# A change to a kernel

A Trainium2 kernel in raw Bass. Each change is traced through the code before it is run; then its result is given, and at the end why.

## The inputs

From the reference program:

~~~python
kernel_name = 'mk_seq_postln_d2_jaxref_r8_37ae21'
~~~

The reference program's inputs, by name, type and shape:

~~~text
L0_attn_x: float32 [4, 1024, 128]
L0_attn_t: float32 [512, 128]
L0_ffn_w_shared_in: float32 [128, 256]
L0_ffn_w_shared_out: float32 [128, 128]
L0_ffn_w1_shared: float32 [128, 256]
L0_ffn_w2: float32 [8, 128, 128]
L0_ffn_w_gate: float32 [128, 8]
L0_ffn_gate_bias: float32 [8]
L1_attn_phazor: float32 [128, 2]
L1_attn_phazor_init: float32 [128, 2]
L1_attn_last_conv_re: float32 [128]
L1_attn_last_conv_im: float32 [128]
L1_ffn_w_shared_in: float32 [128, 256]
L1_ffn_w_shared_out: float32 [128, 128]
L1_ffn_w1_shared: float32 [128, 256]
L1_ffn_w2: float32 [8, 128, 128]
L1_ffn_w_gate: float32 [128, 8]
L1_ffn_gate_bias: float32 [8]
~~~

## The kernel

This version passes the check below. Parts that the changes do not touch are left out, as marked.

~~~python
import numpy as np
import concourse.bass as bass
from concourse import mybir
from contextlib import ExitStack
F32 = mybir.dt.float32
ALU = mybir.AluOpType
ACT = mybir.ActivationFunctionType
AX = mybir.AxisListType
ADD, SUB, MUL = ALU.add, ALU.subtract, ALU.mult
P = 128
BATCH, TIME = 4, 1024
TAPS = 512
CHUNKS = TIME // P
WIDE = BATCH * P
HALF = WIDE // 2
GROUP = 512
TILES = GROUP // P
EXPERTS = 8
HALF_EXPERTS = EXPERTS // 2
EPS = 1e-5
# ... lines 21 to 23 left out
ROOT = float(np.sqrt(3.0) / 2)
ROOT_P = float(1.0 / np.sqrt(P))
GROUPS = 2 * BATCH
UNITS = 2 * GROUPS
ROUTES = 2 * BATCH
NT = 2 * TILES
LAST = UNITS - 1
PARTS = 2
PART_AT = [0, TILES - 1, TILES]
LOGITS = NT * EXPERTS
STRIP = 32
# ... lines 35 to 38 left out
def forward_matrices():
    m = np.zeros((BLOCKS, 4, P, P))
    n2, k2 = np.arange(P)[:, None], np.arange(P)[None, :]
    q_scale = {1: -1, 2: -ROOT, 3: -1, 4: -ROOT, 5: -1}
    for k1 in range(1, 6):
        angle = -2 * np.pi * (k1 + 12 * k2) * n2 / FFT
        c, s, q = np.cos(angle), np.sin(angle), q_scale[k1]
        m[k1] = c, -q * s, s, q * c
    j = np.arange(64)[None, :]
    at0, at6 = -2 * np.pi * 12 * j * n2 / FFT, -2 * np.pi * (6 + 12 * j) * n2 / FFT
    c0, s0, c6, s6 = np.cos(at0), np.sin(at0), np.cos(at6), np.sin(at6)
    s0[:, 0] = np.cos(np.pi * n2[:, 0])
    m[0] = np.hstack([c0, s0]), np.hstack([s0, c0]), np.hstack([c6, s6]), np.hstack([s6, c6])
    return m.astype(np.float32)
def inverse_matrices():
    m = np.zeros((BLOCKS, 4, P, P))
    n2, k2 = np.arange(P)[None, :], np.arange(P)[:, None]
    s_scale = {1: 1, 2: ROOT, 3: -1, 4: ROOT, 5: 1}
    for k1 in range(1, 6):
        angle = 2 * np.pi * (k1 + 12 * k2) * n2 / FFT
        c, s, q = np.cos(angle) * 2 / FFT, np.sin(angle) * 2 / FFT, s_scale[k1]
        m[k1] = c, -s, -s * q, -c * q
    j = np.arange(64)[:, None]
    at0, at6 = 2 * np.pi * 12 * j * n2 / FFT, 2 * np.pi * (6 + 12 * j) * n2 / FFT
    c0, s0, c6, s6 = (f(at) * 2 / FFT for at in (at0, at6) for f in (np.cos, np.sin))
    m[0] = np.vstack([c0, -c0]), np.vstack([-s0, -s0]), np.vstack([c6, -c6]), np.vstack([-s6, -s6])
    m[0, 0, 0] /= 2
    m[0, 0, 64] = np.cos(np.pi * n2[0]) / FFT
    return m.astype(np.float32)
LOADED = 14
FWD_PARTS = [(0, 4), (4, 8), (8, LOADED)]
FWD_SLOT = {3: (0, 1, 1, 14), 1: (2, 3, 3, 15), 5: (4, 5, 5, 16), 2: (6, 17, 7, 18), 4: (8, 19, 9, 20), 0: (10, 11, 12, 13)}
INV_SLOT = {3: (0, 1, 14, 0), 1: (2, 3, 3, 15), 5: (4, 5, 5, 16), 2: (6, 7, 17, 18), 4: (8, 9, 19, 20), 0: (10, 11, 12, 13)}
def loaded(matrices, slots):
    m = np.zeros((P, LOADED, P), np.float32)
# ... lines 74 to 78 left out
def constants():
    return {
        "fwd": loaded(forward_matrices(), FWD_SLOT),
        "inv": loaded(inverse_matrices(), INV_SLOT),
        "ident": np.eye(P, dtype=np.float32),
        "rank": np.tile(np.arange(EXPERTS, 0, -1, dtype=np.float32), (P, 1, 1)),
# ... lines 85 to 97 left out
X_PARTS = [(0, 4), (4, 7), (7, 8)]
# ... lines 99 to 102 left out
SUMMED = [2, 4]
# ... lines 104 to 112 left out
BANKS = [5, 3]
# ... lines 114 to 119 left out
def channel_turns():
    order = [(1, 0), (1, 1), (1, 2), (1, 3)]
    for n in range(UNITS):
        for k in NEXT_TURN.get(n, ()):
            order.append((1, k))
        if 0 <= n - 2 < GROUPS:
            order.append((2, n - 2))
        if 0 <= n - 4 < GROUPS:
# ... lines 128 to 132 left out
def build(nc, d, out):
    ctx = ExitStack()
    with ctx:
        def sb(name, shape, dt=F32):
            return ctx.enter_context(nc.sbuf_tensor(name, shape, dt))
        def sem(name):
            return ctx.enter_context(nc.semaphore(name))
# ... lines 140 to 144 left out
        def home(n, first=0, count=TILES):
            return y_at(n % GROUPS // 2, n % 2 * TILES + first, count)
# ... lines 147 to 151 left out
        def tile_at(half, at, other=None):
            area = (first, second)[half][:, 0:10240].rearrange("p (i c) -> p i c", c=HALF)
            return area[:, at] if other is None else area[:, at:other + 1:other - at]
        flat = [blocks(a[:, 0:10240], 40, HALF) for a in (first, second)]
        u = [[[f[2 * k + i] for i in range(2)] for k in range(BLOCKS)] for f in flat]
        FWD_AT = {name: 12 + i for i, name in enumerate((
# ... lines 158 to 172 left out
        h_shared = blocks(first[:, 9216:10240], 2, GROUP)
        drive = [blocks(second[:, i * 1024:1024 + i * 1024], 2, GROUP) for i in range(2)]
# ... lines 175 to 178 left out
        hs = (blocks(third[:, 0:3072], 6, GROUP) + blocks(third[:, 6144:8704], 5, GROUP) + blocks(hs_more[:], 2, GROUP)
# ... lines 180 to 182 left out
        UNITY = {1.0: ident[:], -1.0: filt[:, 0], 0.5: filt[:, 1], -0.5: filt[:, 2]}
        w_sin = [sb(f"w_sin{l}", [P, 2 * P]) for l in range(2)]
        w_rin = [sb(f"w_rin{l}", [P, 2 * P]) for l in range(2)]
        w_out = [sb(f"w_out{l}", [P, 1 + EXPERTS, P]) for l in range(2)]
# ... lines 187 to 190 left out
        xT = [sb(f"xT{k}", [P, GROUP]) for k in range(GROUPS)]
# ... lines 192 to 196 left out
        ssq, ve, rs = ([sb(f"{n}{i}", [P, TILES]) for i in range(2)] for n in ("ssq", "ve", "rs"))
# ... lines 198 to 202 left out
        eps = sb("eps", [P, NT])
        half_neg, half_pos = sb("half_neg", [P, NT]), sb("half_pos", [P, 1])
# ... lines 205 to 211 left out
        factor = [xT[GROUPS - 2][:], xT[GROUPS - 1][:]]
        def table_tmp(j):
            return xT[4][:, 0:1 << j], xT[5][:, 0:1 << j]
        ps = [ctx.enter_context(nc.psum_tensor(f"ps{i}", [P, GROUP], F32)) for i in range(8)]
# ... lines 216 to 218 left out
        idle_rows = xT[GROUPS - 1][:, 0:HALF]
        last_y = [ps[4], ps[5]]
# ... lines 221 to 228 left out
        gates = nc.dram_tensor("gates", (ROUTES, 2 * EXPERTS * TILES, P), F32).ap()
        x_loaded = [[sem(f"x_loaded{h}_{n}") for n in range(len(X_PARTS))] for h in range(2)]
        t_loaded, param_loaded = sem("t_loaded"), sem("param_loaded")
        fwd_loaded = [sem(f"fwd_loaded{i}") for i in range(3)]
        fwd_made, inv_made = sem("fwd_made"), sem("inv_made")
        inv_loaded, const_loaded = sem("inv_loaded"), sem("const_loaded")
        weights_loaded = [sem(f"weights_loaded{l}") for l in range(2)]
        set_up, padded, rows_set = sem("set_up"), sem("padded"), sem("rows_set")
        tab_sums, factored = sem("tab_sums"), sem("factored")
        dve_t, fwd_step = sem("dve_t"), [sem(f"fwd_step{h}") for h in range(2)]
        unity_made, sums_done, sums_kept = sem("unity_made"), sem("sums_done"), sem("sums_kept")
        t_block, x_block, t_kept = sem("t_block"), sem("x_block"), sem("t_kept")
        products, spectra, z_block, z_kept = sem("products"), sem("spectra"), sem("z_block"), sem("z_kept")
        dve_inv, pool_inv = [sem(f"dve_inv{h}") for h in range(2)], sem("pool_inv")
        inv_scaled = sem("inv_scaled")
        pool_col, pool_tab, act_tab = sem("pool_col"), sem("pool_tab"), sem("act_tab")
        dve_ln1, pool_ln1 = sem("dve_ln1"), sem("pool_ln1")
        normed1 = [sem(f"normed1_{k}") for k in range(GROUPS)]
        mean_found, centred = sem("mean_found"), sem("centred")
        ch_ready, ch_copied = sem("ch_ready"), sem("ch_copied")
        logits_done, logits_kept, logits_turned = sem("logits_done"), sem("logits_kept"), sem("logits_turned")
        dve_gate, exp_done = sem("dve_gate"), sem("exp_done")
        gate_turned, gate_copied = sem("gate_turned"), sem("gate_copied")
        gate_written = [sem(f"gate_written{i}") for i in range(2)]
        spread_done = [[sem(f"spread_done{i}_{part}") for part in range(2)] for i in range(2)]
# ... lines 254 to 259 stand in the diff
        stored = sem("stored")
        out_dram = out.rearrange("b (g n p) c -> p b g n c", p=P, g=2)
        def load_x(engine, half, part):
            lo, hi = X_PARTS[part]
            target = xy[:, half, lo:hi].rearrange("p n c -> p (n c)")
            if part == 2:
                target = tile_at(half, FWD_AT["x3"])
            source = d["L0_attn_x"][:, half, lo:hi].rearrange("p n c -> p (n c)")
            engine.dma_start(target, source).then_inc(x_loaded[half][part], 16)
        def load_fwd(engine, part):
            lo, hi = FWD_PARTS[part]
            engine.dma_start(fwd[:, lo:hi], d["fwd"][:, lo:hi]).then_inc(fwd_loaded[part], 16)
        T_KEPT = 2 * (BLOCKS - 1) + 1
        def spectra_after(half, i):
            return 2 * ((BLOCKS - 1) * half + i + 1)
        def x_turn(n):
            return CH_TURN[(1, n) if n < GROUPS else (3, n - GROUPS)] + 1
        SMALL_STEPS = 2 + 4 * (DOUBLINGS - 1) + 6 * SMALL_TABLES
        TABLES = DOUBLINGS - SMALL_TABLES
        block = ctx.enter_context(nc.Block())
        @block.sync
        def _(sp):
            sp.dma_start(t_in, d["L0_attn_t"]).then_inc(t_loaded, 16)
# ... lines 283 to 292 left out
            for l in range(2):
# ... lines 294 to 296 left out
                sp.dma_start(w_out[l][:, 0], d[name + "w_shared_out"]).then_inc(weights_loaded[l], 16)
                sp.dma_start(w_out[l][:, 1:], d[name + "w2"].rearrange("e h c -> h e c")).then_inc(weights_loaded[l], 16)
# ... lines 299 to 303 left out
            def write_gates(r):
                sp.wait_ge(gate_copied, r + 1)
                batches = ROUTES_OF[r]
                target = gates[batches[0]:batches[-1] + 1].rearrange("r a c -> (r a) c")
                sp.dma_start(target, gateT[r % 2][0:len(batches) * NT * EXPERTS]).then_inc(gate_written[r % 2], 16)
            def spread_part(n, r, g, part):
                first_row = (2 * g + part) * HALF_EXPERTS * TILES
                rows = gates[r, first_row:first_row + HALF_EXPERTS * TILES].rearrange("a c -> (a c)")
                target = wbc[n % 2][:, part * HALF_EXPERTS:(part + 1) * HALF_EXPERTS]
                sp.dma_start(target.rearrange("p e c -> p (e c)"), rows.partition_broadcast(P)).then_inc(
# ... lines 314 to 324 left out
            def store(n):
                sp.wait_ge(normed, n + 1)
                b, g = (n - GROUPS) // 2, n % 2
                sp.dma_start(out_dram[:, b, g], home(n)).then_inc(stored, 16)
# ... lines 329 to 332 left out
            for n in range(UNITS):
# ... lines 334 to 339 left out
                if n - 1 >= GROUPS:
                    store(n - 1)
            sp.wait_ge(normed, LAST + 1)
            sp.dma_start(out_dram[:, BATCH - 1, 1, 0:PART_AT[1]], home(LAST, 0, PART_AT[1])).then_inc(stored, 16)
            sp.wait_ge(stored, 16 * (GROUPS - 1 + PARTS))
        @block.tensor
        def _(pe):
            mm = nc.tensor.matmul
            def filter_block(i):
# ... lines 349 to 352 left out
                for o in range(2):
                    for q in range(2):
                        if k == 0:
                            last_ = mm(t_ps[i % 2][:, (2 * o + q) * P:(2 * o + q + 1) * P], fwd[:, FWD_SLOT[0][2 * q + o], :],
                                       t_u[:, 0, q, :], start=True, stop=True)
                        else:
                            last_ = mm(t_ps[i % 2][:, o * P:(o + 1) * P], fwd[:, FWD_SLOT[k][2 * o + q], :], t_u[:, k, q, :],
                                       start=(q == 0), stop=(q == 1))
                last_.then_inc(t_block, 1)
# ... lines 362 to 372 left out
            def transform_block(half, kind, i, between=None):
                k, turn = ORDER[i], TURNS[half].index((kind, i))
                bank_free(half, turn)
                if kind == "f":
# ... lines 377 to 380 left out
                    matrices, slots, source, done = fwd, FWD_SLOT[k], u[half][k], x_block
                else:
# ... lines 383 to 386 left out
                    matrices, slots, source, done = inv, INV_SLOT[k], spec[half][k], z_block
                for o in range(2):
                    target = banks[half][turn % BANKS[half]][:, o * HALF:(o + 1) * HALF]
                    if k == 0 and kind == "f":
                        last_ = mm(target, matrices[:, slots[2 * o], :], source[o], start=True, stop=True)
                        continue
                    for q in range(2):
                        rows = prod[i % 2][q][:, o * HALF:(o + 1) * HALF] if k == 0 else source[q]
                        last_ = mm(target, matrices[:, slots[2 * o + q], :], rows, start=(q == 0), stop=(q == 1))
                    if o == 0 and between:
                        between()
                last_.then_inc(done, 1)
            def add_rows(k, between=None):
                for o, terms in enumerate(ROW_SUMS[k]):
                    for n, (name, factor_) in enumerate(terms):
                        rows = xy[:, 1, X_ORDER.index(7)] if name == "x7" else tile_at(1, FWD_AT[name])
                        last_ = mm(ps[SUMMED.index(k)][:, o * HALF:(o + 1) * HALF], UNITY[factor_], rows,
# ... lines 404 to 406 left out
                last_.then_inc(sums_done, 1)
            def channels(norm, k):
# ... lines 409 to 411 left out
                elif norm == 2:
                    pe.wait_ge(normed, k + 1)
                else:
                    pe.wait_ge(normed3, k + 1)
                if turn:
                    pe.wait_ge(ch_copied, turn)
                for t in range(TILES):
                    last_ = nc.tensor.transpose(to_ch[:, t * P:(t + 1) * P], home(k, t, 1).rearrange("p t c -> p (t c)"), ident[:])
                last_.then_inc(ch_ready, 1)
            def tokens3(m):
                pe.wait_ge(subbed, m + 1)
                if m:
                    pe.wait_ge(normed3, m)
                for t in range(TILES):
                    last_ = nc.tensor.transpose(to_tok3[:, t * P:(t + 1) * P], zT[m % 2][:, t * P:(t + 1) * P], ident[:])
                last_.then_inc(z_ready, 1)
            def logits(r):
# ... lines 429 to 434 left out
                for j in range(STRIPS):
                    x = xT[2 * (r % BATCH) + j // 2]
                    last_ = mm(r_strips[STRIP * j:STRIP * (j + 1)], w_gate[l][:],
                               x[:, j % 2 * STRIP_TOKENS:(j % 2 + 1) * STRIP_TOKENS], start=True, stop=True)
                last_.then_inc(logits_done, 1)
            def turn_logits(r):
                pe.wait_ge(logits_kept, r + 1)
                for h in range(2):
                    last_ = nc.tensor.transpose(r_turned[r][:, h * P:(h + 1) * P], logit_rows[:, h * P:(h + 1) * P], ident[:])
                last_.then_inc(logits_turned, 1)
# ... lines 445 to 449 left out
            def shared_gate(n):
                l, x = n // GROUPS, xT[n % GROUPS]
# ... lines 452 to 456 left out
                mm(gate_ps[:], w_sin[l][:, 0:P], x[:], start=True, stop=True).then_inc(gate_done, 1)
            def shared_up(n):
                l, x = n // GROUPS, xT[n % GROUPS]
                if n:
                    pe.wait_ge(h_done, 2 * n - 1)
                else:
                    pe.wait_ge(sums_kept, len(SUMMED))
                mm(shared_ps[:], w_sin[l][:, P:2 * P], x[:], start=True, stop=True).then_inc(up_done, 1)
            def hidden_shared(n):
                shared_gate(n)
                shared_up(n)
            def routed_gate(n):
                l, x = n // GROUPS, xT[n % GROUPS]
                pe.wait_ge(silu_done, 2 * n + 1)
                mm(gate_ps[:], w_rin[l][:, 0:P], x[:], start=True, stop=True).then_inc(gate_done, 1)
            def routed_up(n):
                l, x = n // GROUPS, xT[n % GROUPS]
                if n == 0:
                    pe.wait_ge(dve_gate, 4)
                if n == 1:
                    pe.wait_ge(z_kept, 24)
                if n == 2:
                    pe.wait_ge(scaled, EXPERTS)
                if n >= 3:
                    pe.wait_ge(scaled, EXPERTS * n)
                mm(routed_ps(n)[:], w_rin[l][:, P:2 * P], x[:], start=True, stop=True).then_inc(up_done, 1)
            def hidden_routed(n):
                routed_gate(n)
                routed_up(n)
            def tile_rows(target, n, t):
                l, at = n // GROUPS, slice(t * P, (t + 1) * P)
                mm(target[:, at], h_shared[n % 2][:, at], w_out[l][:, 0], start=True, stop=False)
                for e in range(EXPERTS):
                    if t == 0:
                        pe.wait_ge(scaled, EXPERTS * n + e + 1)
                    last_ = mm(target[:, at], hs[(EXPERTS * n + e) % 16][:, at], w_out[l][:, 1 + e], start=False,
                               stop=(e == EXPERTS - 1))
                return last_
            def experts(n, between):
                l = n // GROUPS
                pe.wait_ge(centred, (l + 1) * (1 + EXPERTS))
                if n == 0:
                    pe.wait_ge(z_kept, 24)
                if n >= 2:
                    pe.wait_ge(normed, n - 1)
                if n == 1:
                    pe.wait_ge(z_kept, 24)
                pe.wait_ge(h_done, 2 * n + 1)
                for t in range(TILES):
                    last_ = tile_rows(y_ps[n % 2], n, t)
                    if t == TILES - 1:
                        last_.then_inc(y_ready, 1)
                    for act_between in between.get(t, ()):
                        act_between()
            def last_experts():
                pe.wait_ge(normed, LAST - 1)
                pe.wait_ge(normed3, GROUPS)
                pe.wait_ge(h_done, 2 * LAST + 1)
                for part in range(PARTS):
                    for t in range(PART_AT[part], PART_AT[part + 1]):
                        last_ = tile_rows(last_y[part], LAST, t)
                    last_.then_inc(y_ready, 1)
            def slot(n):
                between = {t: [] for t in range(TILES)}
                if 2 <= n + 1 < UNITS:
                    shared_gate(n + 1)
                    if n - 1 in NEXT_TURN:
                        turn_gates(ROUTE_SLOT[n - 2])
                    shared_up(n + 1)
                if n in NEXT_TURN:
                    batch = ROUTES_OF[ROUTE_SLOT[n - 1]][0]
                    channels(1, NEXT_TURN[n][0])
                    hidden_routed(n + 1)
                    channels(1, NEXT_TURN[n][1])
                    between[0].append(lambda: logits(batch))
                    between[0].append(lambda: channels(2, n - 2))
                    between[0].append(lambda: turn_logits(batch))
                else:
                    if 0 <= n - 2 < GROUPS:
                        channels(2, n - 2)
                    if n - 1 in ROUTE_SLOT:
                        turn_logits(ROUTES_OF[ROUTE_SLOT[n - 1]][0])
                    if 2 <= n + 1 < UNITS:
                        hidden_routed(n + 1)
                if 0 <= n - 3 < GROUPS:
                    between[1].append(lambda: tokens3(n - 3))
                if 0 <= n - 4 < GROUPS:
# ... lines 544 to 551 left out
                if n == LAST:
# ... lines 553 to 555 left out
            def keep_running(count):
                for _ in range(count):
                    mm(to_ch[:, 0:HALF], idle_rows[:, 0:P], idle_rows, start=True, stop=True)
# ... lines 559 to 613 left out
        def _(act):
            run = nc.scalar.activation
            act.dma_start(params[:], d["params"]).then_inc(param_loaded, 16)
            def keep_filter(i):
                k = ORDER[i]
                act.wait_ge(t_block, i + 1)
                if k == 0:
                    run(t_spec[:, 0:4], t_ps[i % 2][:].rearrange("p (a c) -> p a c", a=4), ACT.Copy).then_inc(t_kept, 1)
                    return
                at = 3 * k + 1
                run(t_spec[:, at:at + 2], t_ps[i % 2][:, 0:2 * P].rearrange("p (a c) -> p a c", a=2), ACT.Copy).then_inc(t_kept, 1)
                run(t_spec[:, at + 2], t_ps[i % 2][:, 0:P], ACT.Copy).then_inc(t_kept, 1)
            def make_forward(part):
                act.wait_ge(fwd_loaded[part], 16)
                if part == 0:
                    run(fwd[:, 14:16], fwd[:, 0:3:2], ACT.Copy, scale=-1.0).then_inc(fwd_made, 1)
                if part == 1:
                    run(fwd[:, 16], fwd[:, 4], ACT.Copy, scale=-1.0).then_inc(fwd_made, 1)
                    run(fwd[:, 17], fwd[:, 7], ACT.Copy, scale=ROOT).then_inc(fwd_made, 1)
                    run(fwd[:, 18], fwd[:, 6], ACT.Copy, scale=-ROOT).then_inc(fwd_made, 1)
                if part == 2:
                    run(fwd[:, 19], fwd[:, 9], ACT.Copy, scale=ROOT).then_inc(fwd_made, 1)
                    run(fwd[:, 20], fwd[:, 8], ACT.Copy, scale=-ROOT).then_inc(fwd_made, 1)
            def make_inverse():
                act.wait_ge(inv_loaded, 16)
                run(inv[:, 14], inv[:, 1], ACT.Copy, scale=-1.0).then_inc(inv_made, 1)
                run(inv[:, 15:17], inv[:, 2:5:2], ACT.Copy, scale=-1.0).then_inc(inv_made, 1)
                run(inv[:, 17:20:2], inv[:, 7:10:2], ACT.Copy, scale=ROOT).then_inc(inv_made, 1)
                run(inv[:, 18:21:2], inv[:, 6:9:2], ACT.Copy, scale=-ROOT).then_inc(inv_made, 1)
            def keep_inverse(half, i):
                bank = banks[half][TURNS[half].index(("i", i)) % BANKS[half]]
                act.wait_ge(z_block, 6 * half + i + 1)
                for o in range(2):
                    run(u[half][ORDER[i]][o], bank[:, o * HALF:(o + 1) * HALF], ACT.Copy).then_inc(z_kept, 1)
            def scale_differences():
                act.wait_ge(dve_inv[1], after(INV, "rm"))
                rows = tile_at(1, INV_AT["rm"], INV_AT["sm"])
                run(rows, rows, ACT.Copy, scale=ROOT).then_inc(inv_scaled, 1)
            def halve_sums():
                act.wait_ge(dve_inv[1], after(INV, "m"))
                run(tile_at(1, INV_AT["ph"], INV_AT["mh"]), tile_at(1, INV_AT["p"], INV_AT["m"]), ACT.Copy, scale=0.5).then_inc(
                    inv_scaled, 1)
            def keep_sums(k):
                n = SUMMED.index(k)
                act.wait_ge(sums_done, n + 1)
                run(tile_at(1, 2 * k, 2 * k + 1), ps[n][:].rearrange("p (i c) -> p i c", i=2), ACT.Copy).then_inc(sums_kept, 1)
            def centre_weights(l):
                act.wait_ge(weights_loaded[l], 16 * (5 + STRIPS))
                for e in range(1 + EXPERTS):
                    run(junk[e], w_out[l][:, e], ACT.Copy, scale=-1.0 / P, accum_out=w_mean[l][:, e:e + 1]).then_inc(mean_found, 1)
                for e in range(1 + EXPERTS):
                    act.wait_ge(mean_found, l * (1 + EXPERTS) + e + 1)
                    run(w_out[l][:, e], w_out[l][:, e], ACT.Identity, bias=w_mean[l][:, e:e + 1]).then_inc(centred, 1)
            def normalise1(k):
                b, g = k // 2, k % 2
                act.wait_ge(pool_ln1, (ln1_piece(k) + 1) * 2)
                for t in range(TILES):
                    chunk = g * TILES + t
                    last_ = run(y_chunk(b, chunk), y_chunk(b, chunk), ACT.Identity,
                                bias=sh1[:, b, chunk:chunk + 1], scale=rs1[:, b, chunk:chunk + 1])
                last_.then_inc(normed1[k], 1)
            def copy_channels(norm, k):
                turn = CH_TURN[(norm, k)]
                act.wait_ge(ch_ready, turn + 1)
                if norm == 2:
                    if k >= 4:
                        act.wait_ge(driven, 2 * (k - 3))
                    target = x2T[k % 4]
                else:
                    if norm == 1 and k == 4:
                        act.wait_ge(tab_sums, 2 * TABLES)
                    if norm == 1 and k == GROUPS - 2:
                        act.wait_ge(factored, 4)
                    target = xT[k][:]
                run(target, to_ch[:], ACT.Copy).then_inc(ch_copied, 1)
# ... lines 689 to 702 left out
            def copy_gates(r):
                act.wait_ge(gate_turned, r + 1)
                if r >= 2:
                    act.wait_ge(gate_written[r % 2], 16 * (r // 2))
                rows = len(ROUTES_OF[r]) * NT * EXPERTS
                run(gateT[r % 2][0:rows], r_gateT[0:rows], ACT.Copy).then_inc(gate_copied, 1)
            def tile(n, t):
                return home(n, t, 1).rearrange("p t c -> p (t c)")
            def squares(n):
                act.wait_ge(summed, n + 1)
                if n >= 2:
                    act.wait_ge(pool_ve, n - 1)
                for t in range(TILES):
                    last_ = run(tile(n, t), y_ps[n % 2][:, t * P:(t + 1) * P], ACT.Square, scale=ROOT_P,
                                accum_out=ssq[n % 2][:, t:t + 1])
                last_.then_inc(squared, 1)
            def normalise(n):
                act.wait_ge(pool_rs, n + 1)
                for t in range(TILES):
                    last_ = run(tile(n, t), y_ps[n % 2][:, t * P:(t + 1) * P], ACT.Copy, scale=rs[n % 2][:, t:t + 1])
                last_.then_inc(normed, 1)
            def last_squares(part):
                act.wait_ge(summed, LAST + part + 1)
                if part == 0:
                    act.wait_ge(pool_ve, LAST - 1)
                for t in range(PART_AT[part], PART_AT[part + 1]):
# ... lines 729 to 739 stand in the diff
                    act.wait_ge(pool_rs3, 2 * (m - 1))
                for t in range(TILES):
                    run(tile(m, t), to_tok3[:, t * P:(t + 1) * P], ACT.Copy, scale=-1.0 / P,
                        accum_out=nm3[m % 2][:, t:t + 1]).then_inc(meant3, 1)
                for t in range(TILES):
                    act.wait_ge(meant3, m * TILES + t + 1)
                    last_ = run(tile(m, t), to_tok3[:, t * P:(t + 1) * P], ACT.Square, bias=nm3[m % 2][:, t:t + 1],
                                accum_out=ssq3[m % 2][:, t:t + 1])
                last_.then_inc(squared3, 1)
            def normalise3(m):
                act.wait_ge(pool_rs3, 2 * (m + 1))
                for t in range(TILES):
                    last_ = run(tile(m, t), to_tok3[:, t * P:(t + 1) * P], ACT.Identity,
                                bias=sh3[m % 2][:, t:t + 1], scale=rs3[m % 2][:, t:t + 1])
                last_.then_inc(normed3, 1)
            def table_products(j):
                n, re, im, tmp = 1 << j, powers[:, j, 0:1], powers[:, j, 1:2], table_tmp(j)
                act.wait_ge(pool_tab, SMALL_STEPS)
                if j > SMALL_TABLES:
                    act.wait_ge(tab_sums, 2 * (j - SMALL_TABLES))
                run(cosT[:, n:2 * n], cosT[:, 0:n], ACT.Copy, scale=re).then_inc(act_tab, 1)
                run(tmp[0], sinT[:, 0:n], ACT.Copy, scale=im).then_inc(act_tab, 1)
                run(sinT[:, n:2 * n], sinT[:, 0:n], ACT.Copy, scale=re).then_inc(act_tab, 1)
                run(tmp[1], cosT[:, 0:n], ACT.Copy, scale=im).then_inc(act_tab, 1)
            def factor_products(half):
                at = slice(half * GROUP, (half + 1) * GROUP)
# ... lines 766 to 771 left out
                run(in_re[:, at], cosT[:, at], ACT.Copy, scale=phazor_init[:, 0:1]).then_inc(act_tab, 1)
                run(factor[0], sinT[:, at], ACT.Copy, scale=phazor_init[:, 1:2]).then_inc(act_tab, 1)
                run(in_im[:, at], cosT[:, at], ACT.Copy, scale=phazor_init[:, 1:2]).then_inc(act_tab, 1)
                run(factor[1], sinT[:, at], ACT.Copy, scale=phazor_init[:, 0:1]).then_inc(act_tab, 1)
            def slot(n):
# ... lines 777 to 782 left out
                else:
# ... lines 784 to 789 left out
                    if 0 <= n - 2 < GROUPS:
# ... lines 791 to 797 left out
                if 0 <= n - 4 < GROUPS:
# ... lines 799 to 803 left out
                if 0 <= n - 4 < GROUPS:
# ... lines 805 to 819 left out
                if 0 <= n - 3 < GROUPS:
# ... lines 821 to 832 left out
            for scale in (-1.0, 0.5, -0.5):
                run(UNITY[scale], ident[:], ACT.Copy, scale=scale).then_inc(unity_made, 1)
# ... lines 835 to 847 left out
            keep_logits(0)
            copy_channels(1, 3)
            keep_logits(1)
            exponentials(0)
            keep_inverse(1, 0)
            silu(0, 0)
            keep_inverse(1, 1)
            silu(0, 1)
            table_products(3)
            copy_gates(0)
            keep_inverse(1, 2)
            table_products(4)
            keep_inverse(1, 3)
            scale_differences()
            table_products(5)
            keep_inverse(1, 4)
            table_products(6)
            keep_inverse(1, 5)
            silu(1, 0)
            halve_sums()
            silu(1, 1)
            table_products(7)
# ... lines 870 to 880 stand in the diff
            tt, ts_ = nc.gpsimd.tensor_tensor, nc.gpsimd.tensor_scalar
            for l in range(2):
                nc.gpsimd.memset(w_gate[l][:], 0.0).then_inc(padded, 1)
                nc.gpsimd.memset(bias[l][:], 0.0).then_inc(padded, 1)
            nc.gpsimd.memset(half_neg[:], -0.5).then_inc(set_up, 1)
            nc.gpsimd.memset(eps[:], EPS).then_inc(set_up, 1)
            nc.gpsimd.memset(half_pos[:], 0.5).then_inc(set_up, 1)
            nc.gpsimd.memset(euler[:], float(np.e)).then_inc(set_up, 1)
            nc.gpsimd.memset(cosT[:, 0:1], 1.0).then_inc(pool_tab, 1)
            nc.gpsimd.memset(sinT[:, 0:1], 0.0).then_inc(pool_tab, 1)
            zr, zi = powers[:, :, 0], powers[:, :, 1]
            def decay():
                pool.wait_ge(param_loaded, 16)
                pool.wait_ge(set_up, 4)
                tt(col[:, 0:2], phazor, phazor, MUL).then_inc(pool_col, 1)
                pool.wait_ge(pool_col, 1)
                tt(col[:, 2:3], col[:, 0:1], col[:, 1:2], ADD).then_inc(pool_col, 1)
                pool.wait_ge(pool_col, 2)
                tt(col[:, 3:4], col[:, 2:3], half_pos[:, 0:1], ALU.pow).then_inc(pool_col, 1)
                tt(col[:, 4:5], col[:, 2:3], half_neg[:, 0:1], ALU.pow).then_inc(pool_col, 1)
                pool.wait_ge(pool_col, 4)
                ts_(powers[:, 0, 0:2], phazor, col[:, 4:5], None, MUL).then_inc(pool_col, 1)
                ts_(col[:, 5:6], col[:, 3:4], -1.0, None, MUL).then_inc(pool_col, 1)
                pool.wait_ge(pool_col, 6)
                tt(col[:, 6:7], euler[:, 0:1], col[:, 5:6], ALU.pow).then_inc(pool_col, 1)
                pool.wait_ge(pool_col, 7)
            def square_power(j):
# ... lines 908 to 911 left out
                ts_(powers[:, j + 1, 1:2], re, im, 2.0, MUL, MUL).then_inc(pool_tab, 1)
                pool.wait_ge(pool_tab, 2 + 4 * j + 3)
                tt(zr[:, j + 1:j + 2], powers[:, j, 2:3], powers[:, j, 3:4], SUB).then_inc(pool_tab, 1)
            def small_table(j):
# ... lines 916 to 921 left out
                ts_(cosT[:, n:2 * n], cosT[:, 0:n], re, None, MUL).then_inc(pool_tab, 1)
                ts_(tmp[0], sinT[:, 0:n], im, None, MUL).then_inc(pool_tab, 1)
                ts_(sinT[:, n:2 * n], cosT[:, 0:n], im, None, MUL).then_inc(pool_tab, 1)
                ts_(tmp[1], sinT[:, 0:n], re, None, MUL).then_inc(pool_tab, 1)
# ... lines 926 to 933 left out
            def factor_sums(half):
                at = slice(half * GROUP, (half + 1) * GROUP)
# ... lines 936 to 953 left out
            def inverse_sums(part):
# ... lines 955 to 958 left out
                def y(n, other=None):
                    return xy[:, 1, n] if other is None else xy[:, 1, n:other + 1:other - n]
# ... lines 961 to 974 left out
                    tt(at("qr"), at("q"), at("r"), ADD).then_inc(pool_inv, 1)
                    tt(at("qm", "gv"), at("q", "g"), at("r", "v"), SUB).then_inc(pool_inv, 1)
                    own("qm")
                    tt(y(1, 2), at("qr", "w"), at("s", "gv"), ADD).then_inc(pool_inv, 1)
                if part == 4:
                    tt(y(4, 6), at("w", "ep"), at("gv", "aR"), SUB).then_inc(pool_inv, 1)
                    tt(y(5), at("qr"), at("s"), SUB).then_inc(pool_inv, 1)
                    tt(y(7), at("qm"), at("um"), ADD).then_inc(pool_inv, 1)
            def scale_shift1(piece):
                b, first_, count = LN1_PIECES[piece]
                at = slice(first_, first_ + count)
                pool.wait_ge(dve_ln1, ln1_steps(piece + 1))
                tt(rs1[:, b, at], ve1[:, b, at], half_neg[:, 0:count], ALU.pow).then_inc(pool_ln1, 1)
                pool.wait_ge(pool_ln1, piece * 2 + 1)
                tt(sh1[:, b, at], nm1[:, b, at], rs1[:, b, at], MUL).then_inc(pool_ln1, 1)
            def root(n):
                pool.wait_ge(squared, n + 1)
                tt(ve[n % 2][:], ssq[n % 2][:], eps[:, 0:TILES], ADD).then_inc(pool_ve, 1)
                pool.wait_ge(pool_ve, n + 1)
                if n >= 2:
                    pool.wait_ge(normed, n - 1)
                tt(rs[n % 2][:], ve[n % 2][:], half_neg[:, 0:TILES], ALU.pow).then_inc(pool_rs, 1)
# ... lines 997 to 1007 stand in the diff
                pool.wait_ge(pool_ve3, m + 1)
                if m >= 2:
                    pool.wait_ge(normed3, m - 1)
                tt(rs3[m % 2][:], ve3[m % 2][:], half_neg[:, 0:TILES], ALU.pow).then_inc(pool_rs3, 1)
                pool.wait_ge(pool_rs3, 2 * m + 1)
                tt(sh3[m % 2][:], nm3[m % 2][:], rs3[m % 2][:], MUL).then_inc(pool_rs3, 1)
            def drive_state(m):
                lo, hi = m % 2 * GROUP, (m % 2 + 1) * GROUP
                pool.wait_ge(ch_copied, CH_TURN[(2, m)] + 1)
                if m >= 2:
                    pool.wait_ge(subbed, m - 1)
                else:
                    pool.wait_ge(factored, 2 * (m + 1))
                tt(drive[0][m % 2], x2T[m % 4], in_re[:, lo:hi], MUL).then_inc(driven, 1)
                tt(drive[1][m % 2], x2T[m % 4], in_im[:, lo:hi], MUL).then_inc(driven, 1)
            def turn_state(m):
                lo, hi = m % 2 * GROUP, (m % 2 + 1) * GROUP
                pool.wait_ge(scanned, 2 * m + 2)
                tt(drive[0][m % 2], state[0][:, lo:hi], cosT[:, lo:hi], MUL).then_inc(turned, 1)
                tt(drive[1][m % 2], state[1][:, lo:hi], sinT[:, lo:hi], MUL).then_inc(turned, 1)
                pool.wait_ge(turned, 2 * m + 2)
                if m >= 2:
                    pool.wait_ge(z_ready, m - 1)
                tt(zT[m % 2], drive[0][m % 2], drive[1][m % 2], SUB).then_inc(subbed, 1)
            def slot(n):
# ... lines 1033 to 1045 left out
                if 0 <= n - 2 < GROUPS:
                    drive_state(n - 2)
                if 0 <= n - 3 < GROUPS:
                    root3(n - 3)
                if 0 <= n - 2 < GROUPS:
# ... lines 1051 to 1079 left out
            for part in range(PARTS):
                last_root(part)
        @block.vector
        def _(dve):
            tt, ts_, stt = nc.vector.tensor_tensor, nc.vector.tensor_scalar, nc.vector.scalar_tensor_tensor
            def filter_sums(piece):
# ... lines 1086 to 1089 left out
                if piece == 0:
                    dve.wait_ge(t_loaded, 16)
                    ts_(t0[0:1, :], t0[0:1, :], 1.0, None, ADD).then_inc(dve_t, 1)
# ... lines 1093 to 1174 left out
            def inverse_transform(half, part):
# ... lines 1176 to 1182 left out
                def y(n, other=None):
                    return xy[:, half, n] if other is None else xy[:, half, n:other + 1:other - n]
# ... lines 1185 to 1221 left out
            def moments1(piece):
                b, first_, count = LN1_PIECES[piece]
                at, here = slice(first_, first_ + count), slice(b * NT + first_, b * NT + first_ + count)
# ... lines 1225 to 1238 left out
                ts_(nm1[:, b, at], sums[:, :, 0], -0.5, None, MUL).then_inc(dve_ln1, 1)
                dve.wait_ge(dve_ln1, done + 2)
                stt(qm1[:, b, at], dm1[:, b, at], 0.25, dm1[:, b, at], MUL, MUL).then_inc(dve_ln1, 1)
                ts_(se1[:, b, at], sums[:, :, 1], 1.0 / P, EPS, MUL, ADD).then_inc(dve_ln1, 1)
                dve.wait_ge(dve_ln1, done + 5)
                tt(ve1[:, b, at], se1[:, b, at], qm1[:, b, at], ADD).then_inc(dve_ln1, 1)
            def best(target, source):
                nc.vector.tensor_reduce(target, source, AX.X, ALU.max).then_inc(dve_gate, 1)
            def route_first(r):
# ... lines 1248 to 1262 left out
                for i, b in enumerate(batches):
                    at = slice(i * NT, (i + 1) * NT)
# ... lines 1265 to 1310 left out
            def hidden(n, kind):
                dve.wait_ge(up_done, 2 * n + kind + 1)
                dve.wait_ge(silu_done, 2 * n + kind + 1)
                if kind == 0:
                    target, up = h_shared[n % 2], shared_ps[:]
                else:
                    target = up = routed_ps(n)[:]
                tt(target, up, sil[kind], MUL).then_inc(h_done, 1)
            def scale_rows(n, between):
                dve.wait_ge(h_done, 2 * n + 2)
                rows = routed_ps(n)
                if n == 1:
                    dve.wait_ge(spectra, spectra_after(1, BLOCKS - 2))
                    dve.wait_ge(z_kept, 24)
                for e in range(EXPERTS):
                    if e % HALF_EXPERTS == 0:
                        dve.wait_ge(spread_done[n % 2][e // HALF_EXPERTS], 16 * (n // 2 + 1))
                    tt(hs[(EXPERTS * n + e) % 16], rows[:], wbc[n % 2][:, e], MUL).then_inc(scaled, 1)
                    if e in between:
                        between[e]()
            def tiles(ap):
                return ap.rearrange("p (t c) -> p t c", c=P)
            def add_input(n):
                dve.wait_ge(y_ready, n + 1)
                tt(tiles(y_ps[n % 2][:]), tiles(y_ps[n % 2][:]), home(n), ADD).then_inc(summed, 1)
            def last_input(part):
                lo, hi = PART_AT[part], PART_AT[part + 1]
# ... lines 1338 to 1343 stand in the diff
            def scan(m):
                lo, hi = m % 2 * GROUP, (m % 2 + 1) * GROUP
                dve.wait_ge(pool_col, 13)
                for part in range(2):
                    dve.wait_ge(driven, 2 * m + part + 1)
                    if m >= 2:
                        dve.wait_ge(turned, 2 * m - 3 + part)
                    if m % 2:
                        dve.wait_ge(scanned, 2 * m - 1 + part)
                    start = state[part][:, lo - 1:lo] if m % 2 else col[:, 10 + part:11 + part]
                    nc.vector.tensor_tensor_scan(state[part][:, lo:hi], col[:, 6:7].to_broadcast([P, GROUP]),
                                                 drive[part][m % 2], start, MUL, ADD).then_inc(scanned, 1)
            def slot(n):
                if n:
                    add_input(n - 1)
                between = {}
                if 2 <= n + 1 < UNITS:
                    hidden(n + 1, 0)
                if n in NEXT_TURN:
                    moments1(ln1_piece(TURN_SLOT[n + 1][0]))
                    hidden(n + 1, 1)
                    route_first(ROUTE_SLOT[n - 1])
# ... lines 1366 to 1375 left out
                if 0 <= n - 3 < GROUPS:
# ... lines 1377 to 1379 left out
                if 0 <= n - 2 < GROUPS:
# ... lines 1381 to 1393 left out
            for part in range(4):
                inverse_transform(0, part)
            moments1(0)
            inverse_transform(0, 4)
            moments1(1)
            moments1(2)
            multiply_spectra(1, 0)
            multiply_spectra(1, 1)
            multiply_spectra(1, 2)
            multiply_spectra(1, 3)
            forward_transform(1, 2)
            multiply_spectra(1, 4)
            route_first(0)
            route_second(0)
            multiply_spectra(1, 5)
            hidden(0, 0)
            hidden(0, 1)
            inverse_transform(1, 0)
            inverse_transform(1, 1)
            scale_rows(0, {})
            hidden(1, 0)
            hidden(1, 1)
            scale_rows(1, {})
            for n in range(UNITS):
# ... lines 1418 to 1423 stand in the diff
PARAMS = ["L1_attn_phazor", "L1_attn_phazor_init", "L1_attn_last_conv_re", "L1_attn_last_conv_im"]
def laid_out(name, value):
    if name == "L0_attn_x":
        x = value.reshape(2, 2, CHUNKS, P, P).transpose(3, 0, 2, 1, 4)[:, :, X_ORDER]
        return x.reshape(P, 2, CHUNKS, HALF)
    if name == "L0_attn_t":
        return value.reshape(TAPS // P, P, P)[T_ORDER].transpose(1, 0, 2)
    return value
def kernel(**inputs):
    import concourse.bacc as bacc
    from concourse.bass_utils import run_bass_kernel_spmd
    nc = bacc.Bacc("TRN2", target_bir_lowering=False, num_devices=1)
    arrays, aps = {}, {}
    params = np.hstack([inputs[n].reshape(P, -1) for n in PARAMS])
    for name, value in [(n, inputs[n]) for n in INPUTS] + [("params", params)] + list(constants().items()):
        a = np.ascontiguousarray(laid_out(name, value))
        arrays[f"in_{name}"] = a
        aps[name] = nc.dram_tensor(f"in_{name}", a.shape, mybir.dt.from_np(a.dtype), kind="ExternalInput").ap()
    out = nc.dram_tensor("out_0", (BATCH, TIME, P), F32, kind="ExternalOutput").ap()
    build(nc, aps, out)
    r = run_bass_kernel_spmd(nc, [arrays], core_ids=[0])
    return r.results[0]["out_0"]
~~~

## The check

Each version is built for the chip and then run in the instruction-level simulator with its race detector on. The run must end, and the outputs must be finite and agree with the reference within bounds. A version can fail by a data race, a semaphore race, a deadlock, NaN or inf, wrong values, a read of memory that it has not written, or a refusal by the build. The simulator fills memory that was never written with NaN and refuses most reads of bytes that still belong to an earlier tile.

## Change 1, to the kernel above

~~~diff
--- before.py
+++ after.py
@@ -254,6 +254,7 @@
         gate_done, up_done, silu_done, h_done = (sem(n) for n in ("gate_done", "up_done", "silu_done", "h_done"))
         scaled, y_ready, summed = sem("scaled"), sem("y_ready"), sem("summed")
         squared, pool_ve, pool_rs, normed = sem("squared"), sem("pool_ve"), sem("pool_rs"), sem("normed")
+        last_normed = sem("last_normed")
         driven, scanned, turned, subbed = sem("driven"), sem("scanned"), sem("turned"), sem("subbed")
         z_ready, z_added = sem("z_ready"), sem("z_added")
         meant3, squared3, pool_ve3, pool_rs3, normed3 = sem("meant3"), sem("squared3"), sem("pool_ve3"), sem("pool_rs3"), sem("normed3")
@@ -729,11 +730,12 @@
                     last_ = run(tile(LAST, t), last_y[part][:, t * P:(t + 1) * P], ACT.Square, scale=ROOT_P,
                                 accum_out=ssq[LAST % 2][:, t:t + 1])
                 last_.then_inc(squared, 1)
-            def last_normalise(part):
-                act.wait_ge(pool_rs, LAST + part + 1)
-                for t in range(PART_AT[part], PART_AT[part + 1]):
-                    last_ = run(tile(LAST, t), last_y[part][:, t * P:(t + 1) * P], ACT.Copy, scale=rs[LAST % 2][:, t:t + 1])
-                last_.then_inc(normed, 1)
+            def last_normalise(tiles_):
+                act.wait_ge(pool_rs, LAST + 1)
+                for t in tiles_:
+                    last_ = run(tile(LAST, t), last_y[0][:, t * P:(t + 1) * P], ACT.Copy, scale=rs[LAST % 2][:, t:t + 1])
+                if tiles_[-1] == PART_AT[1] - 1:
+                    last_.then_inc(normed, 1)
             def squares3(m):
                 act.wait_ge(z_added, m + 1)
                 if m >= 2:
@@ -870,11 +872,11 @@
             table_products(8)
             for n in range(UNITS):
                 slot(n)
-            for part in range(PARTS):
-                last_squares(part)
-            for part in range(PARTS):
-                last_normalise(part)
-            act.wait_ge(normed, LAST + PARTS)
+            last_squares(0)
+            last_normalise((0, 1))
+            last_squares(1)
+            last_normalise((2,))
+            act.wait_ge(last_normed, 1)
             act.dma_start(out_dram[:, BATCH - 1, 1, PART_AT[1]:TILES], home(LAST, PART_AT[1], TILES - PART_AT[1])).then_inc(stored, 16)
         @block.gpsimd
         def _(pool):
@@ -997,11 +999,9 @@
             def last_root(part):
                 at = slice(PART_AT[part], PART_AT[part + 1])
                 pool.wait_ge(squared, LAST + part + 1)
-                tt(ve[LAST % 2][:, at], ssq[LAST % 2][:, at], eps[:, at], ADD).then_inc(pool_ve, 1)
-                pool.wait_ge(pool_ve, LAST + part + 1)
                 if part == 0:
                     pool.wait_ge(normed, LAST - 1)
-                tt(rs[LAST % 2][:, at], ve[LAST % 2][:, at], half_neg[:, at], ALU.pow).then_inc(pool_rs, 1)
+                ts_(rs[LAST % 2][:, at], ssq[LAST % 2][:, at], EPS, -0.5, ADD, ALU.pow).then_inc(pool_rs, 1)
             def root3(m):
                 pool.wait_ge(squared3, m + 1)
                 ts_(ve3[m % 2][:], ssq3[m % 2][:], 1.0 / P, EPS, MUL, ADD).then_inc(pool_ve3, 1)
@@ -1338,6 +1338,11 @@
                 y = tiles(last_y[part][:])[:, lo:hi]
                 dve.wait_ge(y_ready, LAST + part + 1)
                 tt(y, y, home(LAST, lo, hi - lo), ADD).then_inc(summed, 1)
+            def last_tile():
+                t = PART_AT[1]
+                dve.wait_ge(pool_rs, LAST + PARTS)
+                ts_(home(LAST, t, 1).rearrange("p t c -> p (t c)"), last_y[1][:, t * P:(t + 1) * P], rs[LAST % 2][:, t:t + 1], None,
+                    MUL).then_inc(last_normed, 1)
             def add_tokens(m):
                 dve.wait_ge(z_ready, m + 1)
                 tt(tiles(to_tok3[:]), tiles(to_tok3[:]), home(m), ADD).then_inc(z_added, 1)
@@ -1418,6 +1423,7 @@
                 slot(n)
             for part in range(PARTS):
                 last_input(part)
+            last_tile()
 INPUTS = ["L0_attn_x", "L0_attn_t", "L0_ffn_w_shared_in", "L0_ffn_w_shared_out", "L0_ffn_w1_shared", "L0_ffn_w2",
           "L0_ffn_w_gate", "L0_ffn_gate_bias", "L1_ffn_w_shared_in", "L1_ffn_w_shared_out", "L1_ffn_w1_shared", "L1_ffn_w2",
           "L1_ffn_w_gate", "L1_ffn_gate_bias"]
~~~

### Trace

1. The hunks in order.
- One semaphore, `last_normed`, is added.
- On ScalarE, `last_normalise` takes a tuple of tiles, always reads `last_y[0]` (ps[4]) and increments `normed` only when its last tile is 2.
- The ScalarE tail becomes squares(0), normalise(0,1), squares(1), normalise(2), a wait on `last_normed`, then the DMA of tile 3.
- On GpSimd, `last_root` drops `ve` and `pool_ve` and writes `rs[1]` from `ssq[1]` in one `ts_` with ADD and pow.
- On VectorE, `last_tile` writes home(15, 3) from ps[5] and `rs[1][:, 3:4]`, and increments `last_normed`. It is called after both `last_input` parts.

2. Constants: UNITS = 16, LAST = 15, TILES = 4, PART_AT = [0, 3, 4], PARTS = 2. Part 0 is tiles 0, 1, 2 and part 1 is tile 3. LAST % 2 = 1, so the buffers are `ssq[1]` and `rs[1]`. The semaphore count grows by one. The printed declarations, including the lists and the eight `normed1` entries, come to far fewer than the 256 that the Trainium skill's overview gives.

3. `normed` counts. `normalise(n)` for n = 0..14 brings it to 15. `last_normalise((0, 1))` has `tiles_[-1]` = 1, which is not PART_AT[1] - 1 = 2, so it adds nothing. `last_normalise((2,))` adds one, reaching 16. Does any printed wait still want 17? The old `act.wait_ge(normed, LAST + PARTS)` is removed. SP waits `LAST + 1` = 16, `store(14)` waits 15, PE waits at most 14 (`last_experts`), and `last_root` waits 14. None is starved.

4. Does `normed` = 16 cover tiles 0 and 1, which SP stores with `home(LAST, 0, PART_AT[1])`? They are issued before tile 2 on ScalarE, whose queue the skill's PSUM page calls strict FIFO. In addition, `last_squares(1)` lies between them, and tile 2's increment fires at its own completion, behind those instructions. The stored slice excludes tile 3, so VectorE's new write cannot collide with SP's read.

5. `pool_rs` counts. `root(0..14)` gives 15, `last_root(0)` gives 16 and `last_root(1)` gives 17. ScalarE waits `LAST + 1` = 16 before tiles (0, 1). Could the increment from part 1 satisfy that wait instead? Part 1 needs `squared` >= 17, which is raised by `last_squares(1)`, issued only after tiles (0, 1). Thus 16 can only mean part 0. For tile 2 the same threshold is already met and `rs[1][:, 2:3]` is final.

6. Is there a cycle in the new order? `last_root(0)` waits `squared` 16, from `last_squares(0)`, already issued by ScalarE, and `normed` 14, from `normalise(13)`. `last_squares(1)` waits `summed` 17, from `last_input(1)`, which waits `y_ready` 17 from PE. `last_experts` waits on `normed` 14, `normed3` 8 and `h_done` 31, and on nothing in ScalarE's tail. `last_root(1)` then raises `pool_rs` to 17, VectorE runs `last_tile`, and ScalarE's wait on `last_normed` 1 is met. VectorE waits for nothing that follows ScalarE's wait on `last_normed`. The chain is acyclic.

7. Removed `pool_ve` increments. It now ends at 15, from `root(0..14)`. `squares(n)` waits n - 1, at most 13 for n = 14; `last_squares(0)` waits 14; `root(n)` waits n + 1, at most 15. All are reachable. The value 14 also means `root(13)` has read `ssq[1]`, so overwriting it is safe, column 3 included, since `last_squares(1)` comes later in the same stream.

8. Does the fused root have its read ordered? It reads `ssq[1][:, at]` after `squared` >= 16 or 17. Squares of part 0 write columns 0..2 and part 1 writes column 3, each with the increment on its last instruction. The intermediate `ve` no longer exists, so its removed wait protects nothing. The write into `rs[1]` could race the old readers in `normalise(13)`; `pool.wait_ge(normed, LAST - 1)` = 14 sits in part 0 and part 1 follows it on the same sequencer. While part 1 writes column 3, ScalarE may read column 2, but these are disjoint bytes.

9. Values of the fused root. `ssq` is the sum of (ROOT_P * y)^2, which is the mean square. `ts_(…, EPS, -0.5, ADD, ALU.pow)` gives (ms + EPS)^-0.5, equal to the old two steps. The argument is positive, so no NaN arises. Is it legal? Both operands are SBUF fp32, which GpSimd can reach. Pow already runs there through `tt`, and two-operation `ts_` with immediates runs in `root3`. Pow as the second operation of a `ts_` on GpSimd appears nowhere in the printed code, and `decay` even uses `half_pos` tiles for it. The Trainium skill does not say that it is forbidden; this leaves a residual build risk.

10. Home(15, 3), access by access. `last_input(1)` reads it on VectorE, then raises `summed` to 17. ScalarE's `last_squares(1)` waits for that and overwrites it with squares as scratch, raising `squared` to 17. `last_root(1)` waits for it and raises `pool_rs` to 17. `last_tile` waits `dve.wait_ge(pool_rs, LAST + PARTS)` = 17 and writes the final values. The scratch write cannot land later. ScalarE's DMA waits for `last_normed`, attached to that very VectorE instruction.

11. PSUM bank 5, the risk of two engines meeting. PE finishes tile 3 before `y_ready` 17; VectorE adds in place before `summed` 17; ScalarE reads before `squared` 17; VectorE reads again after `pool_rs` 17. Meanwhile ScalarE's tile 2 reads `last_y[0]`, ps[4], a different bank, so the collision rule on the PSUM page is not triggered. PE may still write ps[5] during ScalarE's tiles (0, 1) on ps[4], again a different bank. The printed `keep_running` writes `to_ch`; its alias and the PE lines around LAST are left out.

12. Operands of `last_tile`. The input `last_y[1][:, 384:512]` is [128, 128] fp32 in PSUM, matching the column slice that `last_rows` of tile 3 used in `tile_rows` and that `last_input` uses as `[:, 3:4]` of the tiled view. Correction: the PE function is `tile_rows`, with `slice(t * P, (t + 1) * P)`. The scalar is `rs[1][:, 3:4]`, a [P, 1] fp32 operand, written by GpSimd before 17. The output is home(15, 3, 1) rearranged to [128, 128], the shape ScalarE's `tile` had. There is one PSUM tensor input and an SBUF output, legal for VectorE. The product y * rs equals the former Copy with scale.

13. Final store count. `store(8..14)` gives seven, SP's tiles 0..2 one, ScalarE's tile 3 one: nine times 16 = 144, and SP waits 16 * (7 + 2) = 144. Both output regions are disjoint and together cover unit 15.

14. Weighing. Counts, banks and values all close. The riskiest new access is VectorE's write of home(15, 3) over ScalarE's scratch, closed by `dve.wait_ge(pool_rs, LAST + PARTS)`. What remains is whether the build accepts ADD followed by pow in a GpSimd `ts_`; nothing printed shows a refusal. The forecast is a pass.

Verdict before the run: it passes the check (chance of passing: 84 in 100).

### Result

The version was refused by the build.

~~~text
AssertionError: tensor_scalar on nc.gpsimd: op0=add and op1=pow must each be one of bypass, add, subtract, mult, max, min, is_equal, is_gt, is_ge, is_le, is_lt, the Pool engine's TENSOR_SCALAR op set (neuron-cc: NCC_IXCG966 "Instruction engine check failed (Pool)"; a bit-vector op pair is a Vector-engine-only form there, NCC_IBIR766). not_equal and the bit-vector ops run on nc.vector.tensor_scalar; divide, pow, mod and abs_max on neither engine's tensor_scalar
  line 1449, in kernel: build(nc, aps, out)
  line 881, in build: @block.gpsimd
  line 1081, in _: last_root(part)
  line 1004, in last_root: ts_(rs[LAST % 2][:, at], ssq[LAST % 2][:, at], EPS, -0.5, ADD, ALU.pow).then_inc(pool_rs, 1)
~~~

## Trying a fix

Step 9 raised this doubt: line 1004's op0=add is allowed on Pool, but op1=pow is outside the TENSOR_SCALAR set. Change 1 introduced that pair. Tensor_tensor pow already runs in root, so the repair restores ve's ADD, its pool_ve wait and the tt pow, keeping the new tail order otherwise.

~~~diff
--- before.py
+++ after.py
@@ -1002,5 +1002,7 @@
                 if part == 0:
                     pool.wait_ge(normed, LAST - 1)
-                ts_(rs[LAST % 2][:, at], ssq[LAST % 2][:, at], EPS, -0.5, ADD, ALU.pow).then_inc(pool_rs, 1)
+                tt(ve[LAST % 2][:, at], ssq[LAST % 2][:, at], eps[:, at], ADD).then_inc(pool_ve, 1)
+                pool.wait_ge(pool_ve, LAST + part + 1)
+                tt(rs[LAST % 2][:, at], ve[LAST % 2][:, at], half_neg[:, at], ALU.pow).then_inc(pool_rs, 1)
             def root3(m):
                 pool.wait_ge(squared3, m + 1)
~~~

Both operations now use forms that root builds. After 15 increments from root(0..14), the parts bring pool_ve to 16 and 17, exactly what they wait for, and pool_rs reaches the same values. Each part touches its own columns of ve[1]. The remaining risk is a second fault hidden by the refusal, chiefly in last_tile or the left-out PE lines around LAST; the printed waits order its accesses, so a pass is likely. Chance of passing: 90 in 100.

The patched version passed the check.

The pass confirms that `pow` in `tensor_scalar` was the refused form and that the rest of change 1 passes too; the patched version was not run on a chip. The patch cures the fault. It gives up the fused root: each part again takes two GpSimd instructions with a `pool_ve` wait between them. The sum could also be a `ts_` with the immediate EPS and `ADD`, as `root3` computes `ve3`.

## Why change 1 failed

Which ALU ops an instruction accepts depends on the instruction and the engine; here the build's own message gives the set. The assertion looks at the ops and not at the data, so building stops at the first call, `last_root(0)`. Before the change, a `tt` with `ADD` on `eps` and a `tt` with `ALU.pow` on `half_neg` kept these lines legal.

On a chip. The build refuses this version, so no program exists and nothing reaches a chip.

The trace in hindsight. Step 9 reached the deciding instruction and let it through as a residual risk. It argued that "Pow already runs there through `tt`, and two-operation `ts_` with immediates runs in `root3`". The `root3` call uses `MUL, ADD`, which says nothing about pow, and tensor_tensor and tensor_scalar are different instructions.

The printed kernel gave a strong hint. Every pow in it, in `decay`, `scale_shift1`, `root`, `last_root` and `root3`, is a `tt` that reads a filled tile such as `half_neg`, `half_pos` or `euler`. Step 9 noticed this for `decay` alone, and step 14 rested on "nothing printed shows a refusal".

The counts in steps 3, 5 and 13 hold on a recount. Step 7's final `pool_ve` of 15 was right for change 1; in the patched version it ends at 17.

To carry over. When a change gives an instruction an ALU op, as in fusing two instructions into one `tensor_scalar`, check the op against the set that this instruction accepts on that engine; pow accepted by GpSimd's `tensor_tensor` does not make it legal in its `tensor_scalar`, and constant tiles kept only for pow are a hint of that.
